# A change to a kernel

A Trainium2 kernel in raw Bass. Each change is traced through the code before it is run; then its result is given, and at the end why.

## The kernel

This version passes the check below. Parts that the changes do not touch are left out, as marked.

~~~python
import math
from contextlib import ExitStack
import concourse.bass as bass
import concourse.mybir as mybir
from concourse.alu_op_type import AluOpType as ALU
ACT = mybir.ActivationFunctionType
F32 = mybir.dt.float32
F32R = mybir.dt.float32r
BF16 = mybir.dt.bfloat16
I32 = mybir.dt.int32
U8 = mybir.dt.uint8
P = 128
S = 512
D = 512
T = S // P
DT = D // P
HEADS = 16
DH = D // HEADS
GH = P // DH
GROUPS = HEADS // GH
STEPS = GROUPS * T
UNITS = STEPS * GH
# ... lines 23 to 30 left out
START = 1
# ... lines 32 to 36 left out
def apart(engine, passed):
    engine.sem_inc(passed, 1)
def identity(nc, pool, ident, zeroed):
    nc.gpsimd.memset(ident[:, :], 0.0).then_inc(zeroed, 1)
# ... lines 41 to 43 left out
def setup(nc, a, cond_dram, bias_dram):
    B = a["x"].shape[0]
    with ExitStack() as ctx:
        def sb(name, shape, dt=F32):
            return ctx.enter_context(nc.sbuf_tensor("su_" + name, shape, dt))
        def sem(name):
            return ctx.enter_context(nc.semaphore("su_" + name))
        ident = sb("ident", [P, P])
# ... lines 52 to 66 left out
        ps_t = ctx.enter_context(nc.psum_tensor("su_ps_t", [P, 512], F32))
        ps_c = ctx.enter_context(nc.psum_tensor("su_ps_c", [P, 2, 512], F32))
        ps_b = ctx.enter_context(nc.psum_tensor("su_ps_b", [P, 512], F32))
        small_in, wada_in, wo_in = sem("small_in"), sem("wada_in"), sem("wo_in")
        zeroed, ident_made, chain, waved = sem("zeroed"), sem("ident_made"), sem("chain"), sem("waved")
        turned, turned_out, cond_mm, bias_mm = sem("turned"), sem("turned_out"), sem("cond_mm"), sem("bias_mm")
        rows_done, stored = sem("rows_done"), sem("stored")
        SMALL = 7
        with nc.Block() as block:
# ... lines 76 to 92 left out
            def _(pool):
                identity(nc, pool, ident, zeroed).then_inc(ident_made, 1)
            @block.vector
            def _(dve):
# ... lines 97 to 109 left out
                then(v.tensor_scalar(turns[:, :, :], turns[:, :, :], ROUND, None, ALU.add))
                then(v.tensor_scalar(turns[:, :, :], turns[:, :, :], ROUND, None, ALU.subtract))
                for part in (TWO_PI_A, TWO_PI_B, TWO_PI_C):
                    then(v.scalar_tensor_tensor(angle[:, :, :], turns[:, :, :], -part, angle[:, :, :], ALU.mult, ALU.add))
                then(v.tensor_scalar(angle[:, 1, :], angle[:, 1, :], math.pi / 2, None, ALU.add))
# ... lines 115 to 118 left out
                v.tensor_tensor(cond[:, 0:2 * D].rearrange("b (c n) -> b c n", c=2), ps_c[0:B, :, :],
                                b_ada[:, :].rearrange("b (c n) -> b c n", c=2), ALU.add).then_inc(chain, 1)
                dve.wait_ge(chain, done[0] + 1)
                v.tensor_scalar(cond[:, 0:D], cond[:, 0:D], 1.0, None, ALU.add).then_inc(chain, 1)
# ... lines 123 to 125 left out
                v.tensor_tensor(bias[:, :], ps_b[:, :], bo[:, :], ALU.add).then_inc(rows_done, 1)
# ... lines 127 to 135 left out
            def _(pe):
                pe.wait_ge(ident_made, 1)
                pe.wait_ge(waved, 2)
                for t in range(DT):
                    last = nc.tensor.transpose(ps_t[:, t * B:(t + 1) * B], silu[:, t * P:(t + 1) * P], ident[0:B, 0:B])
                last.then_inc(turned, 1)
                pe.wait_ge(turned_out, 1)
                pe.wait_ge(wada_in, 16)
                for c in range(2):
                    for t in range(DT):
                        last = nc.tensor.matmul(ps_c[0:B, c, :], silu_t[:, t, :], w_ada[:, t, c * D:(c + 1) * D],
                                                start=(t == 0), stop=(t == DT - 1))
                last.then_inc(cond_mm, 1)
                pe.wait_ge(wo_in, 48)
                for t in range(DT):
                    last = nc.tensor.matmul(ps_b[:, :], bv[:, t:t + 1].to_broadcast([P, P]), wo[:, t, :],
                                            start=(t == 0), stop=(t == DT - 1))
                last.then_inc(bias_mm, 1)
def attention(nc, a, cond_dram, bias_dram, x1_dram):
    B = a["x"].shape[0]
    with ExitStack() as ctx:
        def sb(name, shape, dt=F32):
            return ctx.enter_context(nc.sbuf_tensor("at_" + name, shape, dt))
        def sem(name):
            return ctx.enter_context(nc.semaphore("at_" + name))
        def bank(name):
            return ctx.enter_context(nc.psum_tensor("at_" + name, [P, 512], F32))
        ident = sb("ident", [P, P])
        split = [[sb(f"{n}_{part}", [P, DT, D], F32R) for part in ("hi", "lo")] for n in ("wq", "wk", "wv")]
        wq, wk, wv = split
        wo = sb("wo", [P, DT, D])
        bq_raw, bq, bk = sb("bq_raw", [P, GROUPS]), sb("bq", [P, GROUPS]), sb("bk", [P, GROUPS])
        bo = sb("bo", [P, D])
# ... lines 169 to 175 stand in the diff
        xn = x_in
        residual = sb("residual", [P, T, D])
        mask_in = sb("mask_in", [P, T, S], U8)
        masked_add = sb("masked_add", [P, T, S], BF16)
        xt = [sb(f"xt_{part}", [P, DT, S], F32R) for part in ("hi", "lo")]
        v_sb = sb("v_sb", [P, T, D])
        q_parts = [sb(f"q_{part}", [P, S], F32R) for part in ("hi", "lo")]
        k_parts = [sb(f"k_{part}", [P, S], F32R) for part in ("hi", "lo")]
# ... lines 184 to 192 stand in the diff
        spoilt = [sb(f"spoilt{i}", [P, GH]) for i in range(2)]
        recip = [sb(f"recip{i}", [P, GH]) for i in range(2)]
        recip_b = [sb(f"recip_b{i}", [P, P]) for i in range(2)]
        ctx_t = sb("ctx_t", [P, GROUPS, S])
        ps_s = [bank(f"ps_s{i}") for i in range(2)]
        ps_p = [bank(f"ps_p{i}") for i in range(2)]
        ps_x = [bank(f"ps_x{i}") for i in range(2)]
# ... lines 200 to 206 stand in the diff
        rounded, weights_split = sem("rounded"), sem("weights_split")
        stacked = [sem(f"stacked{i}") for i in range(2)]
        job_filled = [sem(f"job_filled{i}") for i in range(2)]
        job_taken = [sem(f"job_taken{i}") for i in range(2)]
        scores_ready, scores_biased, probs_ready = sem("scores_ready"), sem("scores_biased"), sem("probs_ready")
        probs_turned = sem("probs_turned")
        turned_taken = [sem(f"turned_taken{i}") for i in range(2)]
        recip_made, recip_ready, recip_spread, recip_copied = sem("recip_made"), sem("recip_ready"), sem("recip_spread"), sem("recip_copied")
        spoil_chain = sem("spoil_chain")
        ctx_ready, ctx_taken, x1_made, x1_stored = sem("ctx_ready"), sem("ctx_taken"), sem("x1_made"), sem("x1_stored")
        JOB_V, JOB_X = 0, T + 2 * (GROUPS - 1)
        JOB_O = [JOB_X + DT + k for k in (1, 3, 4, 5)]
        JOB_Q0, JOB_K0 = JOB_X + DT, JOB_X + DT + 2
        JOBS = T + 2 * GROUPS + DT + T
        NJ = JOBS // 2
        BEFORE = JOB_X // 2
        BEHIND = (1, 3)
        PARTS = DT + 2 * GROUPS
        PART_X, PART_Q0 = 2 * (GROUPS - 1), 2 * (GROUPS - 1) + DT
# ... lines 226 to 232 stand in the diff
        def filled(b, n):
            return NJ * (b + 1) + n // 2 + 1
        def slot_q(g):
# ... lines 236 to 242 stand in the diff
            @block.sync
            def _(sp):
                for counted in job_taken:
                    sp.sem_inc(counted, BEFORE)
                for counted in [*job_taken, *turned_taken, *stacked, x1_stored, mod_chain, norm_chain]:
                    sp.sem_inc(counted, START)
                def next_inputs(n):
# ... lines 250 to 255 stand in the diff
                sp.dma_start(bq_raw[:, :], a["L1_cond_bq"].rearrange("(t p) -> p t", p=P), allow_slow_non_contiguous=True).then_inc(weights_in, 16)
                sp.dma_start(bk[:, :], a["L1_cond_bk"].rearrange("(t p) -> p t", p=P), allow_slow_non_contiguous=True).then_inc(weights_in, 16)
# ... lines 258 to 274 stand in the diff
                g_ = nc.gpsimd
                identity(nc, pool, ident, zeroed).then_inc(ident_made, 1)
# ... lines 277 to 283 stand in the diff
                    g_.tensor_tensor(rstd[:, :], rstd[:, :], power[:, :], ALU.pow).then_inc(rstd_made, 1)
                def modulate(n, t):
                    if t == 0:
                        pool.wait_ge(norm_chain, START + NORM * n + NORM)
                        pool.wait_ge(rstd_made, n + 1)
                    g_.tensor_tensor(xn[:, t, :], xn[:, t, :], cond[:, 0:D], ALU.mult).then_inc(mod_chain, 1)
                    pool.wait_ge(mod_chain, START + MOD * n + 2 + 2 * t)
                    g_.tensor_tensor(xn[:, t, :], xn[:, t, :], cond[:, D:2 * D],
                                     ALU.add).then_inc(xn_ready if t == T - 1 else mod_chain, 1)
# ... lines 293 to 304 stand in the diff
                for t in range(T):
                    modulate(0, t)
                pool.wait_ge(weights_in, 16 * 7)
                pool.wait_ge(weights_split, 6)
                with pool.Fori(0, B) as b:
                    for u in range(UNITS):
# ... lines 311 to 320 stand in the diff
                    ins.then_inc(norm_chain, 1)
# ... lines 322 to 345 stand in the diff
                    yield
                ready()
                apart(dve, passed)
                for t in range(T):
                    link(v.bn_aggr(moments[:, t, :], stats[:, t, :]))
                for _ in range(8):
                    yield
                dve.wait_ge(rstd_made, n + 1)
                ready()
                for t in range(T):
                    link(v.tensor_scalar(xn[:, t, :], xn[:, t, :], moments[:, t, 0:1], rstd[:, t:t + 1],
                                         ALU.subtract, ALU.mult))
                    yield
            @block.vector
            def _(dve):
# ... lines 361 to 365 left out
                v.tensor_scalar(bq[:, :], bq_raw[:, :], DH ** -0.5, None, ALU.mult).then_inc(consts, 1)
                v.tensor_scalar(residual[:, :, :], residual[:, :, :], DH ** -0.5, None, ALU.mult).then_inc(consts, 1)
                dve.wait_ge(consts, 2)
                for k, (raw, (hi, lo)) in enumerate(zip((residual, ctx_t, v_sb), split)):
                    v.tensor_copy(hi[:, :, :], raw[:, :, :]).then_inc(weights_split, 1)
                    dve.wait_ge(weights_split, 2 * k + 1)
                    v.tensor_tensor(lo[:, :, :], raw[:, :, :], hi[:, :, :].bitcast(F32), ALU.subtract).then_inc(weights_split, 1)
                dve.wait_ge(weights_split, 6)
                def take_job(b, job, out, add=None):
                    i = job % 2
                    dve.wait_ge(job_filled[i], filled(b, job))
                    if add is not None:
                        v.tensor_tensor(out, ps_m[i][:, :], add, ALU.add).then_inc(job_taken[i], 1)
                    else:
                        v.tensor_copy(out, ps_m[i][:, :]).then_inc(job_taken[i], 1)
                def take_rest(b, job, part, hi, lo, bias=None):
                    dve.wait_ge(rounded, PARTS * b + DT + 2 + part + 1)
                    i = job % 2
                    if bias is None:
                        v.tensor_tensor(lo, ps_m[i][:, :], hi.bitcast(F32), ALU.subtract).then_inc(job_taken[i], 1)
                    else:
                        v.scalar_tensor_tensor(lo, ps_m[i][:, :], bias, hi.bitcast(F32), ALU.add,
                                               ALU.subtract).then_inc(job_taken[i], 1)
                def rest_q(b, g):
                    take_rest(b, job_q(g), 2 * g - 2, q_parts[0][:, :], q_parts[1][:, :], bq[:, g:g + 1])
                def rest_k(b, g):
                    take_rest(b, job_q(g) + 1, 2 * g - 1, k_parts[0][:, :], k_parts[1][:, :], bk[:, g:g + 1])
                def rest_of_next(b, n):
                    if n < DT:
                        take_rest(b, JOB_X + n, PART_X + n, xt[0][:, n, :], xt[1][:, n, :])
                    elif n == DT:
                        take_rest(b, JOB_Q0, PART_Q0, q_parts[0][:, :], q_parts[1][:, :], bq[:, 0:1])
                    else:
                        take_rest(b, JOB_K0, PART_Q0 + 1, k_parts[0][:, :], k_parts[1][:, :], bk[:, 0:1])
                def bias_and_max(b, u):
                    s, h = u // GH, u % GH
# ... lines 402 to 408 stand in the diff
                def take_turned(b, u):
                    s, h = u // GH, u % GH
                    dve.wait_ge(probs_turned, UNITS * b + u + 1 + RING)
                    if h == 1:
                        dve.wait_ge(ctx_ready, STEPS * b + s + 1)
                    v.tensor_copy(probs_t[s % 2][:, h, :, :].rearrange("p t k -> p (t k)"),
                                  ps_p[u % 2][:, :]).then_inc(turned_taken[u % 2], 1)
                def reciprocal(b, s):
                    dve.wait_ge(probs_ready, UNITS * b + GH * (s + 1))
                    i = s % 2
                    n = 3 * (STEPS * b + s)
                    v.tensor_scalar(spoilt[i][:, :], neg_max[i][:, :], 1.0e10, None, ALU.mult).then_inc(recip_made, 1)
                    v.reciprocal(recip[i][:, :], sums[i][:, :]).then_inc(recip_made, 1)
                    dve.wait_ge(recip_made, n + 2)
                    v.scalar_tensor_tensor(spoilt[i][:, :], neg_max[i][:, :], 1.0e10, spoilt[i][:, :],
                                           ALU.mult, ALU.subtract).then_inc(recip_made, 1)
                    dve.wait_ge(recip_made, n + 3)
                    v.tensor_tensor(recip[i][:, :], recip[i][:, :], spoilt[i][:, :], ALU.add).then_inc(recip_ready, 1)
                def take_ctx(b, s):
                    g, t = s // T, s % T
                    dve.wait_ge(recip_copied, STEPS * b + s + 1)
                    v.tensor_tensor(ctx_t[:, g, t * P:(t + 1) * P], ps_x[s % 2][:, 0:P], recip_b[s % 2][:, :],
                                    ALU.mult).then_inc(ctx_taken, 1)
                def make_mask(n):
                    dve.wait_ge(mask_landed, 16 * n + 16)
                    v.tensor_scalar(masked_add[:, :, :], mask_in[:, :, :], MASKED, None, ALU.mult).then_inc(mask_made, 1)
# ... lines 435 to 437 left out
                for i in range(2):
                    dve.wait_ge(job_taken[i], START + NJ - BEHIND[i])
                    dve.sem_inc(job_taken[i], BEHIND[i])
                with dve.Fori(0, B) as b:
                    for t in (1, 3):
                        take_job(b, JOB_V + t, v_sb[:, t, :])
                    norm = None
                    for t in range(slot_o(T - 1) + 2):
                        if 0 <= t - TAKE < UNITS and (t - TAKE) % 2:
                            take_turned(b, t - TAKE)
                        if t < UNITS:
                            bias_and_max(b, t)
                        if t - 3 >= 0 and t - 3 < UNITS and (t - 3) % GH == GH - 1:
                            reciprocal(b, (t - 3) // GH)
                        for g in range(1, GROUPS):
                            if t == slot_q(g) + 4:
                                rest_q(b, g)
                            if t == slot_q(g) + 8:
# ... lines 456 to 465 stand in the diff
                        for n, slot in enumerate([*range(SLOT_X, SLOT_X + DT), SLOT_Q0 + 3, SLOT_K0 + 3]):
                            if t == slot + 1:
                                rest_of_next(b, n)
                        for j in range(T):
                            if t == slot_o(j) + 1:
                                dve.wait_ge(residual_made, T * b + T)
                                take_job(b, JOB_O[j], residual[:, j, :], add=residual[:, j, :])
            @block.scalar
            def _(act):
                def take_job(b, job, out):
                    i = job % 2
                    act.wait_ge(job_filled[i], filled(b, job))
                    nc.scalar.copy(out, ps_m[i][:, :]).then_inc(job_taken[i], 1)
                def round_job(b, job, out, bias=0.0):
                    i = job % 2
                    act.wait_ge(job_filled[i], filled(b, job))
                    nc.scalar.activation(out, ps_m[i][:, :], ACT.Identity, bias=bias).then_inc(rounded, 1)
                def round_q(b, g):
                    act.wait_ge(stacked[0], START + STACKS * (GROUPS * b + g))
                    round_job(b, job_q(g), q_parts[0][:, :], bq[:, g:g + 1])
                def round_k(b, g):
                    act.wait_ge(stacked[1], START + STACKS * (GROUPS * b + g))
                    round_job(b, job_q(g) + 1, k_parts[0][:, :], bk[:, g:g + 1])
                def round_next(b, n):
                    if n < DT:
                        round_job(b, JOB_X + n, xt[0][:, n, :])
                    elif n == DT:
                        act.wait_ge(stacked[0], START + STACKS * GROUPS * (b + 1))
                        round_job(b, JOB_Q0, q_parts[0][:, :], bq[:, 0:1])
                    else:
                        act.wait_ge(stacked[1], START + STACKS * GROUPS * (b + 1))
                        round_job(b, JOB_K0, k_parts[0][:, :], bk[:, 0:1])
# ... lines 498 to 504 stand in the diff
                    s, h = u // GH, u % GH
                    act.wait_ge(probs_turned, UNITS * b + u + 1 + RING)
                    if h == 0:
                        act.wait_ge(ctx_ready, STEPS * b + s + 1)
                    nc.scalar.copy(probs_t[s % 2][:, h, :, :].rearrange("p t k -> p (t k)"),
                                   ps_p[u % 2][:, :]).then_inc(turned_taken[u % 2], 1)
                def copy_recip(b, s):
# ... lines 512 to 532 stand in the diff
                    for t in range(slot_o(T - 1) + 1):
                        if 0 <= t - TAKE < UNITS and (t - TAKE) % 2 == 0:
                            take_turned(b, t - TAKE)
                        if t < UNITS:
                            exponent(b, t)
                        for g in range(1, GROUPS):
                            if t == slot_q(g) + 4:
# ... lines 540 to 553 stand in the diff
                        act.wait_ge(job_taken[i], START + NJ * (b + 1) + NJ)
                    act.dma_start(x1_dram[b].rearrange("(p t) d -> p t d", t=T), residual[:, :, :]).then_inc(x1_stored, 16)
            @block.tensor
            def _(pe):
                def job(b, n, products, quarters=range(4)):
                    i = n % 2
                    if quarters[0] == 0:
                        pe.wait_ge(job_taken[i], START + NJ * (b + 1) + n // 2)
                    share = len(products) // 4
                    for k in range(share * quarters[0], share * (quarters[-1] + 1)):
                        lhs, rhs = products[k]
                        last = nc.tensor.matmul(ps_m[i][:, :], lhs, rhs, start=(k == 0), stop=(k == len(products) - 1))
                    if quarters[-1] == 3:
                        last.then_inc(job_filled[i], 1)
                def parts(left, l_at, right, r_at):
                    return [(left[i][l_at], right[j][r_at]) for i, j in ((0, 0), (0, 1), (1, 0))]
                def project(b, w, n, g, quarters=range(4)):
                    cols = slice(g * P, (g + 1) * P)
                    job(b, n, [pair for t in range(DT)
                               for pair in parts(w, (slice(None), t, cols), xt, (slice(None), t, slice(None)))],
                        quarters)
                def scores(b, u):
                    s, h = u // GH, u % GH
                    g, t = s // T, s % T
                    if s % T == 0 and h == 0:
                        for i in range(2):
                            pe.wait_ge(stacked[i], START + STACKS * (GROUPS * b + g + 1))
                    if u >= 2:
                        pe.wait_ge(scores_biased, UNITS * b + u - 1)
                    nc.tensor.matmul(ps_s[u % 2][:, :], q_stack[g % 2][:, h, t * P:(t + 1) * P], k_stack[g % 2][:, h, :],
                                     start=True, stop=True).then_inc(scores_ready, 1)
                def turn(b, u):
                    s, h = u // GH, u % GH
                    pe.wait_ge(probs_ready, UNITS * b + u + 1)
# ... lines 588 to 594 stand in the diff
                    if t == 0:
                        for i in range(2):
                            pe.wait_ge(turned_taken[i], START + (UNITS // 2) * b + 2 * s + 2)
                        pe.wait_ge(ctx_taken, STEPS * b + s + 1)
                    for h in range(GH):
                        col = g * P + h * DH
                        last = nc.tensor.matmul(ps_x[s % 2][h * DH:(h + 1) * DH, 0:P], v_sb[:, t, col:col + DH],
                                                probs_t[s % 2][:, h, t, :], start=(t == 0), stop=(t == T - 1))
                    if t < T - 1:
                        return
                    last.then_inc(ctx_ready, 1)
                    pe.wait_ge(recip_ready, STEPS * b + s + 1)
                    for h in range(GH):
                        last = nc.tensor.matmul(ps_x[s % 2][h * DH:(h + 1) * DH, P:2 * P],
                                                recip[s % 2][:, h:h + 1].to_broadcast([P, DH]), ident[:, :],
                                                start=True, stop=True)
                    last.then_inc(recip_spread, 1)
                def turn_x(b, t):
                    i = t % 2
                    if t == 0:
                        pe.wait_ge(xn_ready, b + 2)
                    pe.wait_ge(job_taken[i], START + NJ * (b + 1) + (JOB_X + t) // 2)
                    for j in range(T):
                        last = nc.tensor.transpose(ps_m[i][:, j * P:(j + 1) * P], xn[:, j, t * P:(t + 1) * P], ident[:, :])
                    last.then_inc(job_filled[i], 1)
                def first_group(b, which, quarters=range(4)):
                    if which == 0 and quarters[0] == 0:
                        for i in range(2):
                            pe.wait_ge(job_taken[i], START + NJ * (b + 1) + (JOB_X + DT) // 2)
                    project(b, (wq, wk)[which], (JOB_Q0, JOB_K0)[which], 0, quarters)
# ... lines 625 to 627 left out
                pe.sem_inc(probs_turned, RING)
# ... lines 629 to 638 left out
                with pe.Fori(0, B) as b:
                    for j in range(T):
                        job(b, JOB_V + j, [pair for t in range(DT)
                                           for pair in parts(xt, (slice(None), t, slice(j * P, (j + 1) * P)),
                                                             wv, (slice(None), t, slice(None)))])
                    for t in range(slot_o(T - 1) + 1):
                        if t < UNITS:
                            scores(b, t)
                        if 0 <= t - TURN < UNITS:
                            turn(b, t - TURN)
                        s, part = (t - CONTEXT) // GH, (t - CONTEXT) % GH
                        if 0 <= s < STEPS:
                            context(b, s, part)
                        for g in range(1, GROUPS):
                            part = t - slot_q(g)
# ... lines 654 to 662 left out
                        for j in range(T):
                            if t == slot_o(j):
                                pe.wait_ge(ctx_taken, STEPS * b + STEPS - T + j + 1 + 2)
                                job(b, JOB_O[j], [(ctx_t[:, g, j * P:(j + 1) * P], wo[:, g, :]) for g in range(GROUPS)])
def feed_forward(nc, a, x1_dram, y_dram):
    B = a["x"].shape[0]
    with ExitStack() as ctx:
        def sb(name, shape, dt=F32):
            return ctx.enter_context(nc.sbuf_tensor("ff_" + name, shape, dt))
        def sem(name):
            return ctx.enter_context(nc.semaphore("ff_" + name))
        def bank(name):
            return ctx.enter_context(nc.psum_tensor("ff_" + name, [P, 512], F32))
        ident = sb("ident", [P, P])
# ... lines 677 to 704 left out
        weights_in, zeroed, ident_made = sem("weights_in"), sem("zeroed"), sem("ident_made")
        pick_chain, picked, consts = sem("pick_chain"), sem("picked"), sem("consts")
        setup_mm, setup_taken = sem("setup_mm"), sem("setup_taken")
        x1_landed, norm_chain, rstd_made, hidden_ready = sem("x1_landed"), sem("norm_chain"), sem("rstd_made"), sem("hidden_ready")
        filled = [sem(f"filled{i}") for i in range(4)]
        taken = [sem(f"taken{i}") for i in range(4)]
        x1_base, expert_chain = sem("x1_base"), sem("expert_chain")
        x2_base, y_chain, rstd_y_made, y_ready, y_stored = sem("x2_base"), sem("y_chain"), sem("rstd_y_made"), sem("y_ready"), sem("y_stored")
        passed = sem("passed")
        eps_chain, gamma_done = sem("eps_chain"), sem("gamma_done")
# ... lines 715 to 721 left out
        NORM = 3 * T
        Y_NORM = 3 * T
        WEIGHTS = 16
        with nc.Block() as block:
            @block.sync
            def _(sp):
                for counted in [*taken, y_stored, x2_base]:
                    sp.sem_inc(counted, START)
# ... lines 730 to 756 left out
                sp.wait_ge(y_stored, START + 16 * B)
                sp.wait_ge(x1_landed, 16 * B + 16)
            @block.gpsimd
            def _(pool):
                g_ = nc.gpsimd
                identity(nc, pool, ident, zeroed).then_inc(ident_made, 1)
                g_.memset(eps[:, :], EPS).then_inc(ident_made, 1)
                pool.wait_ge(ident_made, 2)
                g_.memset(power[:, :], -0.5).then_inc(eps_chain, 1)
                def inverse_deviation(n, out, source, ready, chain_before, made):
                    pool.wait_ge(ready, chain_before)
                    pool.wait_ge(eps_chain, n)
                    g_.tensor_tensor(out[:, :], source[:, :, 1], eps[:, :], ALU.add).then_inc(eps_chain, 1)
                    pool.wait_ge(eps_chain, n + 1)
                    g_.tensor_tensor(out[:, :], out[:, :], power[:, :], ALU.pow).then_inc(made, 1)
                def base_of_x2(b):
                    pool.wait_ge(norm_chain, NORM * b + NORM)
                    pool.wait_ge(x2_base, START + b)
                    pool.wait_ge(taken[(JOB_UP + T - 1) % 4], START + NJ * b)
                    g_.tensor_tensor(x2[:, :, :], x1[:, :, :], b2[:, :].unsqueeze(1).to_broadcast([P, T, D]),
                                     ALU.add).then_inc(x1_base, 1)
                pool.wait_ge(weights_in, 16 * WEIGHTS)
                inverse_deviation(1, rstd, moments, norm_chain, 2 * T, rstd_made)
                with pool.Fori(0, B) as b:
                    base_of_x2(b)
                    inverse_deviation(2 * b + 2, rstd, moments, norm_chain, NORM * b + NORM + 2 * T, rstd_made)
                    pool.wait_ge(filled[(JOB_X + DT - 1) % 4], NJ * b + (JOB_X + DT - 1) // 4 + 1)
                    g_.tensor_tensor(x2[:, :, :], x2[:, :, :], up_b[:, :].unsqueeze(1).to_broadcast([P, T, D]),
                                     ALU.add).then_inc(x2_base, 1)
# ... lines 786 to 788 left out
                    g_.tensor_tensor(y[:, :, :], y[:, :, :], gamma[:, :].unsqueeze(1).to_broadcast([P, T, D]),
                                     ALU.mult).then_inc(gamma_done, 1)
                    pool.wait_ge(gamma_done, b + 1)
                    g_.tensor_tensor(y[:, :, :], y[:, :, :], beta[:, :].unsqueeze(1).to_broadcast([P, T, D]),
                                     ALU.add).then_inc(y_ready, 1)
# ... lines 794 to 800 left out
            def normalise(dve, v, out, source, moments, rstd, chain):
                for t in range(T):
                    v.tensor_scalar(out[:, t, :], source[:, t, :], moments[:, t, 0:1], rstd[:, t:t + 1],
                                    ALU.subtract, ALU.mult).then_inc(chain, 1)
            @block.vector
            def _(dve):
# ... lines 807 to 836 left out
                with dve.Fori(0, B) as b:
                    def take(job):
                        dve.wait_ge(filled[job % 4], NJ * b + job // 4 + 1)
                        return ps[job % 4][:, :]
                    for t in range(1, DT, 2):
                        v.tensor_scalar(ht[:, t, :], take(JOB_H + t), g2[:, t:t + 1], beta2[:, t:t + 1],
                                        ALU.mult, ALU.add).then_inc(taken[(JOB_H + t) % 4], 1)
# ... lines 844 to 847 left out
                    v.tensor_scalar(expert[0][:, :], ident[:, :], pick_now[:, EXPERTS:EXPERTS + 1], None,
                                    ALU.mult).then_inc(expert_chain, 1)
                    for e in range(EXPERTS):
                        dve.wait_ge(expert_chain, E + 3 + e)
                        v.scalar_tensor_tensor(expert[(e + 1) % 2][:, :], experts_t[:, e, :], pick_now[:, e:e + 1],
                                               expert[e % 2][:, :], ALU.mult, ALU.add).then_inc(expert_chain, 1)
# ... lines 854 to 856 left out
                    for i in range(4):
                        dve.wait_ge(filled[i], NJ * b + 1)
                    normalise(dve, v, hidden, x1, moments, rstd, norm_chain)
                    dve.wait_ge(x1_base, b + 1)
                    for t in range(T):
                        v.tensor_tensor(x2[:, t, :], take(JOB_2 + t), x2[:, t, :], ALU.add).then_inc(taken[(JOB_2 + t) % 4], 1)
                    for t in range(1, DT, 2):
                        v.tensor_copy(x2t[:, t, :], take(JOB_X + t)).then_inc(taken[(JOB_X + t) % 4], 1)
                    v.tensor_scalar(mixed[:, :], take(JOB_MIX), shift_now[:, :], None, ALU.add).then_inc(taken[JOB_MIX % 4], 1)
                    dve.wait_ge(x2_base, START + b + 1)
                    dve.wait_ge(y_stored, START + 16 * b)
                    for t in range(T):
                        v.tensor_tensor(y[:, t, :], take(JOB_UP + t), x2[:, t, :], ALU.add).then_inc(taken[(JOB_UP + t) % 4], 1)
                    for t in range(T):
                        dve.wait_ge(taken[(JOB_UP + t) % 4], START + NJ * b + (JOB_UP + t) // 4 + 1)
# ... lines 872 to 874 left out
                    for job in EMPTY:
                        dve.wait_ge(filled[job % 4], NJ * b + job // 4 + 1)
                        dve.sem_inc(taken[job % 4], 1)
            @block.scalar
            def _(act):
                act.wait_ge(weights_in, 16 * WEIGHTS)
                with act.Fori(0, B) as b:
                    def take(job):
                        act.wait_ge(filled[job % 4], NJ * b + job // 4 + 1)
# ... lines 884 to 890 left out
                    for t in range(0, DT, 2):
                        nc.scalar.copy(x2t[:, t, :], take(JOB_X + t)).then_inc(taken[(JOB_X + t) % 4], 1)
# ... lines 893 to 895 left out
            def _(pe):
                pe.wait_ge(weights_in, 16 * WEIGHTS)
                pe.wait_ge(ident_made, 1)
                for k in range(6):
                    if k >= 4:
                        pe.wait_ge(setup_taken, k - 3)
                    for i in range(4):
                        source = down[:, i * P:(i + 1) * P] if k == 0 else up[:, i, :] if k == 1 else experts[:, 4 * (k - 2) + i, :]
                        last = nc.tensor.transpose(ps[k % 4][:, i * P:(i + 1) * P], source, ident[:, :])
                    last.then_inc(setup_mm, 1)
# ... lines 906 to 911 left out
                with pe.Fori(0, B) as b:
# ... lines 913 to 917 left out
                    def product(job, pairs):
                        free(job)
                        for k, (lhs, rhs) in enumerate(pairs):
                            last = nc.tensor.matmul(ps[job % 4][:, :], lhs, rhs, start=(k == 0), stop=(k == len(pairs) - 1))
                        last.then_inc(filled[job % 4], 1)
                    def turn(job, source):
                        for t in range(DT):
                            free(job + t)
                            for j in range(T):
                                last = nc.tensor.transpose(ps[(job + t) % 4][:, j * P:(j + 1) * P],
# ... lines 928 to 950 left out
def stencil(nc, a, y_dram, edge_dram, ghost_dram, out_dram):
    B = a["x"].shape[0]
    W = D + 2
    with ExitStack() as ctx:
        def sb(name, shape, dt=F32):
            return ctx.enter_context(nc.sbuf_tensor("st_" + name, shape, dt))
        def sem(name):
            return ctx.enter_context(nc.semaphore("st_" + name))
# ... lines 959 to 982 left out
        passed = sem("passed")
        LINKS = 24
        with nc.Block() as block:
# ... lines 986 to 1021 left out
            def _(pool):
                g_ = nc.gpsimd
# ... lines 1024 to 1036 left out
            def _(dve):
# ... lines 1038 to 1053 left out
                with dve.Fori(0, B) as b:
                    k = [0]
                    def link(ins):
                        ins.then_inc(dve_chain, 1)
                        k[0] += 1
                    def ready():
                        dve.wait_ge(dve_chain, START + LINKS * b + k[0])
# ... lines 1061 to 1123 left out
def program(nc, a, out_dram):
    B = a["x"].shape[0]
# ... lines 1126 to 1147 left out
~~~

## The check

Each version is built for the chip and then run in the instruction-level simulator with its race detector on. The run must end, and the outputs must be finite and agree with the reference within bounds. A version can fail by a data race, a semaphore race, a deadlock, NaN or inf, wrong values, a read of memory that it has not written, or a refusal by the build. The simulator fills memory that was never written with NaN and refuses most reads of bytes that still belong to an earlier tile.

## Change 1, to the kernel above

~~~diff
--- before.py
+++ after.py
@@ -169,7 +169,7 @@
         power, eps = sb("power", [P, T]), sb("eps", [P, T])
         x_in = sb("x_in", [P, T, D])
         cond = sb("cond", [P, COND])
-        rot_a, rot_b = sb("rot_a", [P, D]), sb("rot_b", [P, D])
+        rot_a, rot_b = sb("rot_a", [P, P]), sb("rot_b", [P, P])
         stats = sb("stats", [P, T, 6])
         moments = sb("moments", [P, T, 2])
         rstd = sb("rstd", [P, T])
@@ -184,9 +184,10 @@
         KR = 3 * DH
         q_stack = [sb(f"q_stack{i}", [KR, GH, S], F32R) for i in range(2)]
         k_stack = [sb(f"k_stack{i}", [KR, GH, S], F32R) for i in range(2)]
-        RING = 8
+        SLOTS = 4
+        RING = SLOTS * GH
         passed = ctx.enter_context(nc.semaphore("at_passed"))
-        probs = [sb(f"probs{i}", [P, S]) for i in range(RING)]
+        probs = sb("probs", [P, RING, S])
         probs_t = [sb(f"probs_t{i}", [P, GH, T, P]) for i in range(2)]
         neg_max = [sb(f"neg_max{i}", [P, GH]) for i in range(2)]
         sums = [sb(f"sums{i}", [P, GH]) for i in range(2)]
@@ -200,7 +201,7 @@
         ps_m = [bank(f"ps_m{i}") for i in range(2)]
         weights_in, zeroed, ident_made, consts = sem("weights_in"), sem("zeroed"), sem("ident_made"), sem("consts")
         x_landed, cond_landed, mask_landed = sem("x_landed"), sem("cond_landed"), sem("mask_landed")
-        bias_landed = [sem(f"bias_landed{i}") for i in range(RING)]
+        bias_landed = [sem(f"bias_landed{i}") for i in range(SLOTS)]
         mask_made, bias_masked = sem("mask_made"), sem("bias_masked")
         norm_chain, rstd_made, xn_ready, residual_made = sem("norm_chain"), sem("rstd_made"), sem("xn_ready"), sem("residual_made")
         mod_chain = sem("mod_chain")
@@ -226,7 +227,7 @@
         TURN, TAKE, CONTEXT, SPREAD = 3, 4, 9, 12
         STACKS = 16 * 3 * GH
         MOD = 2 * T
-        NORM = 8 + 3 * T
+        NORM = 8 * T + 3 * T
         bias_dram_tiles = a["fside_Bx16xSxS_0"].rearrange("b h (p t) k -> b h t p k", t=T)
         def job_q(g):
             return T + 2 * (g - 1)
@@ -236,7 +237,7 @@
             return max((g - 1) * T * GH - 5, 0)
         def slot_o(j):
             return (STEPS - T + j) * GH + SPREAD + 3
-        STACK_RATE = (0, 3, 2, 2)
+        STACK_AT = (2, 3, 6, 10)
         SLOT_X = slot_o(0) - 6
         SLOT_Q0, SLOT_K0 = SLOT_X + DT, SLOT_X + DT + 4
         with nc.Block() as block:
@@ -250,6 +251,15 @@
                     sp.dma_start(x_in[:, :, :], a["x"][n].rearrange("(p t) d -> p t d", t=T)).then_inc(x_landed, 16)
                     sp.dma_start(cond[:, :], cond_dram[n].partition_broadcast(P)).then_inc(cond_landed, 16)
                     sp.dma_start(mask_in[:, :, :], a["mask_Bx1xSxS_bk0"][n, 0].rearrange("(p t) k -> p t k", t=T)).then_inc(mask_landed, 16)
+                def stack(b, g, which):
+                    parts, out, order = ((q_parts, q_stack, (0, 0, 1)), (k_parts, k_stack, (0, 1, 0)))[which]
+                    job = job_q(g) + which if g else (JOB_Q0, JOB_K0)[which]
+                    sp.wait_ge(job_taken[job % 2], START + filled(b if g else b - 1, job))
+                    apart(sp, passed)
+                    for h in range(GH):
+                        for row, part in enumerate(order):
+                            sp.dma_start(out[g % 2][row * DH:(row + 1) * DH, h, :].bitcast(F32),
+                                         parts[part][h * DH:(h + 1) * DH, :].bitcast(F32)).then_inc(stacked[which], 16)
                 next_inputs(0)
                 for w, n in ((residual, "Wq"), (ctx_t, "Wk"), (v_sb, "Wv"), (wo, "Wo")):
                     sp.dma_start(w[:, :, :], a["L1_cond_" + n].rearrange("(t p) n -> p t n", p=P)).then_inc(weights_in, 16)
@@ -258,17 +268,23 @@
                 sp.dma_start(bo[:, :], bias_dram).then_inc(weights_in, 16)
                 with sp.Fori(0, B) as b:
                     following = sp.snap((b + 1) % B)
-                    for u in range(UNITS):
-                        s, h = u // GH, u % GH
-                        if u == 16:
+                    for s in range(STEPS):
+                        sp.wait_ge(probs_turned, UNITS * b + GH * s + GH)
+                        apart(sp, passed)
+                        g, t, slot = s // T, s % T, s % SLOTS
+                        sp.dma_start(probs[:, slot * GH:(slot + 1) * GH, :],
+                                     bias_dram_tiles[b, g * GH:(g + 1) * GH, t].rearrange("h p k -> p h k")).then_inc(bias_landed[slot], 16)
+                        if s == 4:
                             sp.wait_ge(residual_made, T * b + T)
                             apart(sp, passed)
                             sp.wait_ge(mask_made, b + 1)
                             apart(sp, passed)
                             next_inputs(following)
-                        sp.wait_ge(probs_turned, UNITS * b + u + 1)
-                        apart(sp, passed)
-                        sp.dma_start(probs[u % RING][:, :], bias_dram_tiles[b, (s // T) * GH + h, s % T]).then_inc(bias_landed[u % RING], 16)
+                        for g in range(GROUPS):
+                            if s == STACK_AT[g]:
+                                stack(b, g, 0)
+                            if s == STACK_AT[g] + 1:
+                                stack(b, g, 1)
                 sp.wait_ge(x1_stored, START + 16 * B)
             @block.gpsimd
             def _(pool):
@@ -277,7 +293,7 @@
                 g_.memset(power[:, :], -0.5).then_inc(ident_made, 1)
                 g_.memset(eps[:, :], EPS).then_inc(ident_made, 1)
                 def inverse_deviation(n):
-                    pool.wait_ge(norm_chain, START + NORM * n + 8 + 2 * T)
+                    pool.wait_ge(norm_chain, START + NORM * n + NORM - T)
                     pool.wait_ge(mod_chain, START + MOD * n)
                     g_.tensor_tensor(rstd[:, :], moments[:, :, 1], eps[:, :], ALU.add).then_inc(mod_chain, 1)
                     pool.wait_ge(mod_chain, START + MOD * n + 1)
@@ -293,12 +309,14 @@
                 def mask_unit(b, u):
                     if u == 0:
                         pool.wait_ge(mask_made, b + 1)
-                    pool.wait_ge(bias_landed[u % RING], 16 * (UNITS // RING) * b + 16 * (u // RING + 1))
-                    g_.tensor_tensor(probs[u % RING][:, :], probs[u % RING][:, :], masked_add[:, (u // GH) % T, :],
+                    if u % GH == 0:
+                        pool.wait_ge(bias_landed[u // GH % SLOTS], 16 * (STEPS // SLOTS) * b + 16 * (u // RING + 1))
+                    g_.tensor_tensor(probs[:, u % RING, :], probs[:, u % RING, :], masked_add[:, (u // GH) % T, :],
                                      ALU.add).then_inc(bias_masked, 1)
                 def residual_of(b, t):
                     if t == 0:
                         pool.wait_ge(x1_stored, START + 16 * b)
+                        pool.wait_ge(xn_ready, b + 1)
                     g_.tensor_tensor(residual[:, t, :], xn[:, t, :], bo[:, :], ALU.add).then_inc(residual_made, 1)
                 pool.wait_ge(ident_made, 3)
                 inverse_deviation(0)
@@ -311,10 +329,10 @@
                         mask_unit(b, u)
                         if 6 <= u < 6 + T:
                             residual_of(b, u - 6)
-                        if u == 30:
+                        if u == 31:
                             inverse_deviation(b + 1)
-                        if u >= 43 and (u - 43) % 3 == 0 and (u - 43) // 3 < T:
-                            modulate(b + 1, (u - 43) // 3)
+                        if u >= 44 and (u - 44) % 3 == 0 and (u - 44) // 3 < T:
+                            modulate(b + 1, (u - 44) // 3)
             def norm_steps(dve, v, n):
                 k = [0]
                 def link(ins):
@@ -322,24 +340,22 @@
                     k[0] += 1
                 def ready():
                     dve.wait_ge(norm_chain, START + NORM * n + k[0])
-                x4 = x_in[:, :, :].rearrange("p t (f c) -> p (t f) c", c=4)
-                y4 = xn[:, :, :].rearrange("p t (f c) -> p (t f) c", c=4)
+                x4 = x_in[:, :, :].rearrange("p t (f c) -> p t f c", c=4)
+                y4 = xn[:, :, :].rearrange("p t (f c) -> p t f c", c=4)
                 sin, cos = cond[:, 2 * D:2 * D + 2], cond[:, 2 * D + 2:2 * D + 4]
-                for c in range(2):
-                    first, second = x4[:, :, 2 * c], x4[:, :, 2 * c + 1]
-                    ready()
-                    if c == 0:
-                        dve.wait_ge(x_landed, 16 * n + 16)
-                        dve.wait_ge(cond_landed, 16 * n + 16)
-                    link(v.tensor_scalar(rot_a[:, :], second, sin[:, c:c + 1], None, ALU.mult))
-                    yield
-                    link(v.tensor_scalar(rot_b[:, :], first, sin[:, c:c + 1], None, ALU.mult))
-                    yield
-                    ready()
-                    link(v.scalar_tensor_tensor(y4[:, :, 2 * c], first, cos[:, c:c + 1], rot_a[:, :], ALU.mult, ALU.add))
-                    yield
-                    link(v.scalar_tensor_tensor(y4[:, :, 2 * c + 1], second, cos[:, c:c + 1], rot_b[:, :], ALU.mult, ALU.subtract))
-                    yield
+                dve.wait_ge(x_landed, 16 * n + 16)
+                dve.wait_ge(cond_landed, 16 * n + 16)
+                for t in range(T):
+                    for c in range(2):
+                        first, second = x4[:, t, :, 2 * c], x4[:, t, :, 2 * c + 1]
+                        ready()
+                        link(v.tensor_scalar(rot_a[:, :], second, sin[:, c:c + 1], None, ALU.mult))
+                        link(v.tensor_scalar(rot_b[:, :], first, sin[:, c:c + 1], None, ALU.mult))
+                        yield
+                        ready()
+                        link(v.scalar_tensor_tensor(y4[:, t, :, 2 * c], first, cos[:, c:c + 1], rot_a[:, :], ALU.mult, ALU.add))
+                        link(v.scalar_tensor_tensor(y4[:, t, :, 2 * c + 1], second, cos[:, c:c + 1], rot_b[:, :], ALU.mult, ALU.subtract))
+                        yield
                 ready()
                 for t in range(T):
                     link(v.bn_stats(stats[:, t, :], xn[:, t, :]))
@@ -402,7 +418,7 @@
                     dve.wait_ge(scores_ready, UNITS * b + u + 1)
                     dve.wait_ge(bias_masked, UNITS * b + u + 1)
                     apart(dve, passed)
-                    tile = probs[u % RING][:, :].rearrange("p (k t) -> p t k", t=T)
+                    tile = probs[:, u % RING, :].rearrange("p (k t) -> p t k", t=T)
                     v.tensor_tensor_reduce(tile, ps_s[u % 2][:, :].rearrange("p (t k) -> p t k", t=T), tile,
                                            -1.0, 3.0e38, ALU.add, ALU.min,
                                            neg_max[s % 2][:, h:h + 1]).then_inc(scores_biased, 1)
@@ -456,10 +472,12 @@
                                 rest_k(b, g)
                         if t >= SPREAD + 1 and (t - SPREAD - 1) % GH == 0 and (t - SPREAD - 1) // GH < STEPS:
                             take_ctx(b, (t - SPREAD - 1) // GH)
-                        if t == 14:
+                        if t == 16:
                             norm = norm_steps(dve, v, b + 1)
                         if norm:
                             next(norm, None)
+                            if t % 2:
+                                next(norm, None)
                         if t == UNITS:
                             dve.wait_ge(bias_masked, UNITS * b + UNITS)
                             make_mask(b + 1)
@@ -498,7 +516,7 @@
                 def exponent(b, u):
                     s, h = u // GH, u % GH
                     act.wait_ge(scores_biased, UNITS * b + u + 1)
-                    tile = probs[u % RING][:, :]
+                    tile = probs[:, u % RING, :]
                     nc.scalar.activation(tile, tile, ACT.Exp, scale=-1.0, bias=neg_max[s % 2][:, h:h + 1],
                                          accum_out=sums[s % 2][:, h:h + 1]).then_inc(probs_ready, 1)
                 def take_turned(b, u):
@@ -512,21 +530,9 @@
                     act.wait_ge(recip_spread, STEPS * b + s + 1)
                     act.wait_ge(ctx_taken, STEPS * b + s + 1)
                     nc.scalar.copy(recip_b[s % 2][:, :], ps_x[s % 2][:, P:2 * P]).then_inc(recip_copied, 1)
-                def stack(b, g, which, first, last):
-                    parts, out, order = ((q_parts, q_stack, (0, 0, 1)), (k_parts, k_stack, (0, 1, 0)))[which]
-                    if first == 0:
-                        job = job_q(g) + which if g else (JOB_Q0, JOB_K0)[which]
-                        act.wait_ge(job_taken[job % 2], START + filled(b, job))
-                    for copy in range(first, last):
-                        h, row = copy // 3, copy % 3
-                        part = order[row]
-                        act.dma_start(out[g % 2][row * DH:(row + 1) * DH, h, :].bitcast(F32),
-                                      parts[part][h * DH:(h + 1) * DH, :].bitcast(F32)).then_inc(stacked[which], 16)
                 act.wait_ge(consts, 1)
                 for n in range(DT + 2):
                     round_next(-1, n)
-                for which in range(2):
-                    stack(-1, 0, which, 0, 3 * GH)
                 with act.Fori(0, B) as b:
                     for t in (0, 2):
                         take_job(b, JOB_V + t, v_sb[:, t, :])
@@ -540,14 +546,9 @@
                                 round_q(b, g)
                             if t == slot_q(g) + 8:
                                 round_k(b, g)
-                            k = STACK_RATE[g] * (t - slot_q(g) - 5)
-                            if 0 <= k < 6 * GH:
-                                stack(b, g, k // (3 * GH), k % (3 * GH), k % (3 * GH) + STACK_RATE[g])
                         for n, slot in enumerate([*range(SLOT_X, SLOT_X + DT), SLOT_Q0 + 3, SLOT_K0 + 3]):
                             if t == slot + 1:
                                 round_next(b, n)
-                            if t == slot + 2 and n >= DT:
-                                stack(b, 0, n - DT, 0, 3 * GH)
                         if t >= SPREAD + 1 and (t - SPREAD - 1) % GH == 0 and (t - SPREAD - 1) // GH < STEPS:
                             copy_recip(b, (t - SPREAD - 1) // GH)
                     for i in range(2):
@@ -588,7 +589,7 @@
                     pe.wait_ge(turned_taken[u % 2], START + (UNITS // 2) * b + u // 2)
                     for t in range(T):
                         last = nc.tensor.transpose(ps_p[u % 2][:, t * P:(t + 1) * P],
-                                                   probs[u % RING][:, t:S:T], ident[:, :])
+                                                   probs[:, u % RING, t:S:T], ident[:, :])
                     last.then_inc(probs_turned, 1)
                 def context(b, s, t):
                     g = s // T
~~~

### Trace

1. Hunks in diff order.
   - `rot_a`, `rot_b` shrink to [P, P].
   - `RING` goes from 8 to 16. `probs` becomes one [P, 16, S] tensor, and `bias_landed` becomes four semaphores.
   - `NORM` becomes 44. `STACK_RATE` gives way to `STACK_AT = (2, 3, 6, 10)`.
   - `stack` moves from the ACT queue to the sync queue, with its wait on `job_taken`.
   - The sync loop runs over 16 steps, with one bias DMA for four units.
   - Pool: new `norm_chain` threshold, one bias wait per four units, an added `xn_ready` wait, inverse at u=31, modulate from u=44.
   - `norm_steps` works per t, starts at t=16, and advances twice on odd t.
   - DVE, ACT and PE index `probs` by `u % RING`. The ACT stacking, its prologue included, is removed.

2. Space. Bytes per partition:
   - ident 512, split weights 49152, wo 8192, bq_raw/bq/bk 48, bo 2048, power and eps 32: 59984.
   - x_in 8192, cond 4112 (1028 values are addressed), rots 1024, stats/moments/rstd 144: 73456.
   - residual 8192, mask_in 2048, masked_add 4096, xt 16384, v_sb 8192, q/k parts 8192: 120560.
   - q/k stacks 32768, probs 32768, probs_t 16384: 202480.
   - Small tiles 128, recip_b 1024, ctx_t 8192: 211824.

   The Trainium skill's SBUF page gives about 208 KiB usable, 212992 bytes. About 1.1 KiB remains, and roughly 0.9 KiB if small tiles are padded to 32 bytes. The width of `cond` is in an unprinted line. On the printed lines it fits, and the 3072 bytes saved on the rots are what make it fit.

3. Bias slots. Step s writes indices 4(s%4) to 4(s%4)+3, and unit u reads u%16, which is the same place. PE's `sem_inc(probs_turned, RING)` gives 16 at the start. At s=0..3 of b=0 the thresholds 4, 8, 12, 16 are met. At s=4 the threshold 20 means units 0–3 are turned, so slot 0 is free; at s=15 the threshold 64 means 48 units, so slot 3's units 44–47 are free. The pool wait for u=16 is 64b+32, the second DMA of slot 0; for u=60 it is 64b+64, the fourth DMA of slot 3. The DMA source [b, 4 heads, t] gives h p k, rearranged to p h k, matching [128, 4, 512]. Units h=1..3 follow the wait at h=0 on the same Pool queue. Closed.

4. Do the stacking counts hold after the prologue stack is gone? Formerly the order was group 0 in the prologue, then 1, 2, 3 and the next 0. Now each batch stacks 0, 1, 2, 3. PE's `STACKS * (GROUPS * b + g + 1)` with g=0 is the (4b+1)th stack, issued at s=2 and s=3 of batch b. ACT's `round_next` waits for 4(b+1) stacks, reached at s=10 and 11. For b=-1 that threshold is START. Counts agree.

5. The new `job_taken` waits. JOB_X=10, NJ=10, JOB_Q0=14, JOB_K0=16. `filled(-1, 14)` is 8 and `filled(-1, 16)` is 9. `job_taken[0]` starts at 5+START, then jobs 10, 12, 14, 16 bring 6, 7, 8, 9 above START. DVE adds `BEHIND` only after reaching START+9, so it cannot meet either wait early. For group 1, job 4 in batch b needs START+10(b+1)+3, the third take of that bank. PE refills a bank only after its preceding take, so the increments of ACT and DVE are ordered.

6. Can the stack overwrite a group still being read? Group 2 goes into `q_stack[0]`. At s=6 only 12 units need be turned. However, `job_taken` for job 6 comes from `rest_q` at DVE t=15 (slot_q(2)=11), after `bias_and_max(b, 15)`, which waits for `scores_ready` 16. All group 0 score matmuls are complete. K follows at t=19. Group 3 comes at t=31, after score 31, so `q_stack[1]` is free. Group 0 of the next batch follows JOB_Q0's rest at DVE t=65, after every score. Group 1 comes after the next batch's units have begun. Closed by the DVE wait.

7. `stacked` as a semaphore: PE's wait for group 1 at t=16 may come after group 2's DMAs have begun incrementing. Can group 2's part increments stand in for group 1's? Group 2's stack follows `rest_q`, which waits on `rounded`; ACT raised it in `round_q(b, 2)` after waiting for the whole of group 1's q stack. K has the same chain. All group 1 increments precede, so the threshold is already met. The same chain guards `q_parts` against being rewritten under a DMA.

8. Deadlock through the sync queue.
   - s=3 blocks on `rest_q(b, 1)` at DVE t=4. That needs bias steps 0 and 1 and group 0's stacks, all issued earlier.
   - s=4 needs 4 turned and residual at Pool u=9 (bias step 2), then blocks on t=8.
   - s=6 blocks on t=15 (step 3); s=7 loads first, then blocks on t=19 (step 4).
   - s=10 needs t=31 (step 7), s=11 needs t=35 (step 8).
   - s=2 of the next batch needs t=65, after all sixteen loads of the previous batch.

   No wait looks forward.

9. Normalisation count: 4 t × 2 c × 4 links is 32, plus 4 bn_stats, 4 bn_aggr, 4 scales: 44, equal to `NORM`. Pool's threshold of 40 follows bn_aggr. Each [P, 128] slice fits the rots, since D/4=128. `ready()` separates rot writes from their reads and from the next rewrite; the in-place writes follow both products.

10. Normalisation schedule: the aggregate is the 21st call, at t=29; the `rstd_made` wait is the 29th, at t=35. Pool's inverse after u=31 needs bias step 7 and the t=29 aggregate, not DVE t=35. The last scale is call 32, t=37; modulate starts at u=44 and ends at u=53, before SLOT_X=57. The generator finishes within the batch.

11. Input reuse: s=4 waits for `residual_made`, and residual now waits for `xn_ready` b+1, so x_in and cond reads by Pool are complete. PE's `turn_x` reads precede JOB_Q0, which sync already waited for at s=2. `mask_made` covers `mask_in`. DVE's t=16 wait on `x_landed` needs only s=4.

12. Forecast. No fault follows from the printed lines. The riskiest access is sync's rewrite of `q_stack[0]` for group 2, closed by the `scores_ready` wait ahead of `rest_q` on DVE. The narrowest margin is SBUF space. A pass is expected.

Verdict before the run: it passes the check (chance of passing: 83 in 100).

### Result

The version passed the check.

## Why change 1 passed

A near version failed with a data race:

~~~text
RaceCondition: Single-core race (core 0)
READ(at_x_in) without proper synchronization with prior op WRITE(at_x_in) which is Pool instruction #22, but this READ is only synchronized with Pool instructions through #21.
Prior Instruction I-512 :  PL TensorTensor wait:S[at_mod_chain]>=9 out=[dt.float32@at_x_in_set+1536:[[2048, 128], [1, 512]]] in=[dt.float32@at_x_in_set+1536:[[2048, 128], [1, 512]], dt.float32@at_cond_set+512:[[1028, 128], [1, 512]]] op=AluOpType.add  update:S[at_xn_ready]++1
[cut]
~~~

From that version to this one:

~~~diff
--- before.py
+++ after.py
@@ -317,4 +317,5 @@
                     if t == 0:
                         pool.wait_ge(x1_stored, START + 16 * b)
+                        pool.wait_ge(xn_ready, b + 1)
                     g_.tensor_tensor(residual[:, t, :], xn[:, t, :], bo[:, :], ALU.add).then_inc(residual_made, 1)
                 pool.wait_ge(ident_made, 3)
~~~

The easiest place to break is Pool's `residual_of`, which reads `xn[:, t, :]`; `xn = x_in`. In `modulate`, the adds for t=0..2 raise `mod_chain`, and the t=3 mult and its `mod_chain` wait order them. The t=3 add raises only `xn_ready`. The near version lacks `pool.wait_ge(xn_ready, b + 1)`. Its message names that add: offset 1536, `at_mod_chain>=9` (START 1 + 2 + 2·3), Pool #22, with the reader synchronized only through #21. The reader is not named; likely it is the residual read at u=9.

The old kernel had no such wait. With RING 8, `mask_unit` at u=8 and 9 waited for second-round bias DMAs. Sync issued those after `probs_turned` 9 and 10, so after PE had really turned units 0 and 1, downstream of PE's `xn_ready` wait (its prologue call of `turn_x` is left out, so that link is likely). With RING 16 the pre-increment alone covers steps 0 to 3, units 0 to 15, and that indirect order vanishes for batch 0. The added wait restores it; `modulate(0, 3)` supplies the first count.

The rule, that a later read needs proper synchronization after the earlier Pool write, comes from the message. All operands here start at partition 0, so each Q7 core likely reads only its own partitions; the chip effect was not run.

The trace in hindsight. The outcome was right, but the near version's hazard was closed only in passing. Step 11 notes that "residual now waits for `xn_ready` b+1", yet uses it only to clear the DMA reuse of `x_in` and `cond`; it never asks what ordered Pool's own read after the t=3 add once RING doubled. Steps 3 to 8 carry the forecast on slots, stacks and deadlock, and their counts recompute. Step 2's 211824 bytes also recompute; its assumed `cond` width is confirmed by the 1028 stride in the message, and the pass settles that space suffices. Steps 4 to 7 on stacking agree with the race-free run.

To carry over. When a ring is deepened, check which early units now run on pre-incremented credit, and whether a read elsewhere relied on the old wait to order it after a write, including a write on its own Pool queue.
